# A change to a kernel

A Trainium2 kernel in raw Bass. Each change is traced through the code before it is run; then its result is given, and at the end why.

## The inputs

From the reference program:

~~~python
kernel_name = 'mk_audio_tower_d1_tok_audfeat2048_r4_5f5965'
~~~

The reference program's inputs, by name, type and shape:

~~~text
x: float32 [64, 250, 64]
L0_tok_W: float32 [1024, 512]
L0_tok_b: float32 [512]
L0_tok_g1: float32 [1024]
L0_tok_b1: float32 [1024]
L0_tok_g2: float32 [512]
L0_tok_b2: float32 [512]
L0_attn_Wq: float32 [512, 512]
L0_attn_Wk: float32 [512, 512]
L0_attn_Wv: float32 [512, 512]
L0_attn_Wo: float32 [512, 512]
L0_attn_gamma: float32 [32]
L0_attn_beta: float32 [32]
L0_ffn_gate_w: float32 [64, 512]
L0_ffn_w_gate: float32 [64, 512, 352]
L0_ffn_w_up: float32 [64, 512, 352]
L0_ffn_w_down: float32 [64, 352, 512]
L0_ffn_sw_gate: float32 [512, 704]
L0_ffn_sw_up: float32 [512, 704]
L0_ffn_sw_down: float32 [704, 512]
~~~

## The kernel

This version passes the check below. Parts that the changes do not touch are left out, as marked.

~~~python
from contextlib import ExitStack
import concourse.bass as bass
from concourse import mybir
ALU = mybir.AluOpType
ACT = mybir.ActivationFunctionType
AX = mybir.AxisListType
F32 = mybir.dt.float32
F16 = mybir.dt.float16
U32 = mybir.dt.uint32
P = 128
SEQ = 15
TILE = 8 * SEQ
EPS_TOK, EPS = 1e-6, 1e-5
TOP = 6
CAP = 64
BANK = 512
def build(nc, x, x_cols, w_tok, b_tok, gb1, g2, b2, wq_t, wk_t, wv_t, wo_t, gamma, beta, gate_t,
          w_gate, w_up, w_down, sw_gate, sw_up, sw_down, out):
    TOK, IN = x.shape
    HID = w_tok.shape[1]
    TILES = TOK // TILE
    KI, KH = IN // P, HID // P
    D = gamma.shape[0]
    HEADS = HID // D
    E, _, I = w_gate.shape
    IC = [(c * P, min(P, I - c * P)) for c in range(-(-I // P))]
    SI = sw_gate.shape[1]
    ROW = HID + E
    ALL = TOK + CAP
    EPAIRS = E // 2
    ROUND = 4
# ... lines 32 to 37 left out
    with ctx:
# ... lines 39 to 41 left out
        def sem(name, first=0):
            s = ctx.enter_context(nc.semaphore(name))
            start[name] = first
            return s
        def done(eng, s, n, each=1):
            eng.wait_ge(s, (n + 1) * each + start[s.name])
        def reusable(eng, s, n, depth):
            assert start[s.name] >= depth
            eng.wait_ge(s, n + 1 + start[s.name] - depth)
        def held(eng, s, value, carrier):
            eng.wait_ge(s, value)
            eng.sem_inc(carrier, 1)
        bank = [ctx.enter_context(nc.psum_tensor(f"bank{i}", [P, BANK], F32)) for i in range(8)]
# ... lines 55 to 58 left out
        logits = sb("logits", [TILE, TILES, E])
        ident = sb("ident", [P, P])
        FULL = I // P
# ... lines 62 to 73 left out
        RING = 2 * GU + WD
# ... lines 75 to 77 left out
        wt = wmem[:, 0:KI * HID].rearrange("p (c n) -> p c n", c=KI)
# ... lines 79 to 81 left out
        wq, wk, wv, wo = (attn_w(i) for i in range(4))
        assert KH * SI <= KI * HID and KH * SI + 2 * len(HC) * HID <= 3 * KH * HID
        swg = wmem[:, 0:KH * SI].rearrange("p (c n) -> p c n", c=KH)
        swu = wmem[:, KI * HID:KI * HID + KH * SI].rearrange("p (c n) -> p c n", c=KH)
# ... lines 86 to 88 left out
        ring1 = sb("ring1", [P, RING])
# ... lines 90 to 92 left out
        work = sb("work", [P, WORK])
        def carve(part, words):
            a = work_words[part]
            work_words[part] += words
            assert work_words[part] <= WORK, (part, work_words)
            return work[:, a:a + words]
        xT = carve(0, KI * TILE).rearrange("p (c q) -> p c q", c=KI)
        xin = carve(0, IN).rearrange("p (c q) -> p c q", c=KI)
# ... lines 101 to 104 left out
        qk = carve(0, 2 * HID)
        sq = carve(0, 2 * HID)
        zi = sq[:, 0:KH * TILE]
# ... lines 108 to 117 stand in the diff
        slots = carve(0, TOP * CAP // 2).bitcast(F16).rearrange("p (k s) -> p k s", k=TOP)
        chosen = carve(0, TOP * E // 2).bitcast(F16).rearrange("p (k e) -> p k e", k=TOP)
# ... lines 120 to 129 left out
        xgT = [carve(2, KH * P).rearrange("p (c q) -> p c q", c=KH) for _ in range(2)]
        act = [carve(2, I) for _ in range(2)]
        hT = [carve(2, len(IC) * P).rearrange("p (c q) -> p c q", c=len(IC)) for _ in range(2)]
        ys = [carve(2, HID) for _ in range(ROUND)]
# ... lines 134 to 142 left out
        gam = sb("gam", [P, D])
        nb = sb("nb", [TILE, 4])
        bet = sb("bet", [TILE, D])
        eps_tok = sb("eps_tok", [P, 1])
        eps = sb("eps", [P, 1])
# ... lines 148 to 151 left out
        st_x = sb("st_x", [TILE, 2, 6])
# ... lines 153 to 166 left out
        mask = sb("mask", [TILE, E], F16)
        before = sb("before", [TILE, E], F16)
        upper = sb("upper", [TILE, TILE], F16)
        ones_b = sb("ones_b", [TILE, TILE], F16)
        token_no = sb("token_no", [TILE, 1])
# ... lines 172 to 174 left out
        token = sb("token", [P, EPAIRS])
# ... lines 176 to 182 left out
        xT_in = sem("xT_in")
# ... lines 184 to 188 left out
        w_qk_in = [sem(f"w_qk_in{i}") for i in range(2)]
        w_v_in = sem("w_v_in")
        gam_in = sem("gam_in")
        qk_fold = [sem(f"qk_fold{i}") for i in range(2)]
        bet_ok = sem("bet_ok")
# ... lines 194 to 199 stand in the diff
        consts = sem("consts")
        consts_v = sem("consts_v")
        x_st = sem("x_st"); x_mv = sem("x_mv"); x_sd = sem("x_sd"); x_rs = sem("x_rs")
        h_mm = sem("h_mm", 1)
        h_add = sem("h_add", 1)
        h_st = sem("h_st"); h_mv = sem("h_mv"); h_sd = sem("h_sd"); h_rs = sem("h_rs")
        h_g = sem("h_g"); h_b = sem("h_b")
        a_st = sem("a_st"); a_mv = sem("a_mv"); a_sd = sem("a_sd"); a_rs = sem("a_rs")
        a_nb = sem("a_nb"); r_nb = sem("r_nb")
# ... lines 209 to 211 left out
        qkv_mm = sem("qkv_mm", 3)
# ... lines 213 to 220 left out
        s_sq = sem("s_sq", 4)
        s_ok = sem("s_ok")
        pv_mm = sem("pv_mm", 1)
        z_add = sem("z_add"); z_inv = sem("z_inv")
# ... lines 225 to 233 left out
        lg_ev = sem("lg_ev", 2)
        x2T_ev = sem("x2T_ev", 2)
        sw_in = sem("sw_in")
        zero_out = sem("zero_out")
        rt = sem("rt")
        place_mm = sem("place_mm")
        idx_mm = sem("idx_mm", 1)
        list_add = sem("list_add", 3)
        rt_exp = sem("rt_exp")
# ... lines 243 to 250 left out
        xg_tp = sem("xg_tp", 2)
        xg_ev = sem("xg_ev", 1)
        g_mm = sem("g_mm", 2)
        u_mm = sem("u_mm", 2)
        silu = sem("silu", 2)
        h_ok = sem("h_ok", 1)
        h_tp = sem("h_tp", 2)
        hT_ev = sem("hT_ev", 1)
        y_mm = sem("y_mm", 2)
        y_ev = sem("y_ev", 1)
        added = sem("added")
        added_all = sem("added_all", 4)
        sx_cp = sem("sx_cp")
        sgu_mm = sem("sgu_mm")
        s_silu = sem("s_silu")
        sh_ok = sem("sh_ok")
        sh_tp = sem("sh_tp", 2)
        shT_ev = sem("shT_ev", 1)
        sy_mm = sem("sy_mm", 1)
        sy_ev = sem("sy_ev", 1)
# ... lines 271 to 275 left out
        def tile_rows(a, t, c):
            return a[bass.ds(t * TILE, TILE), :].rearrange("t (c q) -> t c q", c=c)
        def columns_of_x(t):
            return x_cols[bass.ds(t * P, P), :].rearrange("p (c q) -> p c q", c=KI)
        gamma_row = gamma.rearrange("(a d) -> a d", a=1)
# ... lines 281 to 301 left out
        def load_again(sp, slot, pieces, pair, turn_no, freed_by=None):
# ... lines 303 to 315 left out
        def bcast_head(r):
            return r[:, :].unsqueeze(1).to_broadcast([TILE, HEADS, D])
        def per_head(s):
# ... lines 319 to 355 stand in the diff
                    done(sp, h_mm, t + 2)
                    sp.dma_start(xT, columns_of_x(t + 3)).then_inc(xT_in, 16)
                if rows:
                    done(sp, x_mv, t + 3)
                    sp.dma_start(xin[0:TILE], tile_rows(x, t + 4, KI)).then_inc(x_in, 16)
# ... lines 361 to 363 left out
                done(sp, x2_ok, t)
                sp.dma_start(table[bass.ds(t * TILE, TILE), 0:HID].rearrange("t (c q) -> t c q", c=KH),
# ... lines 366 to 371 stand in the diff
                dense_turn(t, True, True)
            dense_turn(TILES - 4, True, False)
            done(sp, h_mm, TILES - 1)
            sp.dma_start(swg, sw_gate.rearrange("(p c) n -> p c n", p=P)).then_inc(sw_in, 16)
# ... lines 376 to 378 left out
            sp.dma_start(swu, sw_up.rearrange("(p c) n -> p c n", p=P)).then_inc(sw_in, 16)
# ... lines 380 to 504 left out
        def _(act_):
# ... lines 506 to 509 left out
            def root(k, before, after, t, e):
                done(act_, before, t)
                nc.scalar.activation(sd[:, k:k + 1], mv[:, k, 1:2], ACT.Sqrt, bias=e[0:TILE, 0:1])\
                    .then_inc(after, 1)
# ... lines 514 to 517 left out
            def v_taken(t):
                done(act_, qkv_mm, 3 * t + 2)
                if not isinstance(t, int) or t:
                    done(act_, pv_mm, t - 1)
                nc.scalar.copy(vv[0:TILE, :], bank[6][0:TILE, :]).then_inc(v_ev, 1)
# ... lines 523 to 535 left out
            def x2_normed(t):
                done(act_, r_nb, t)
                reusable(act_, x2_tp, t, 1)
                if not isinstance(t, int) or t:
                    act_.wait_ge(x2_out, 16 * t)
                nc.scalar.activation(x2[0:TILE], row_of_h(t), ACT.Identity, bias=nb[:, 3:4], scale=rs[:, 3:4])\
                    .then_inc(x2_ok, 1)
# ... lines 543 to 550 left out
            def scores_squared(t, groups):
                for g in groups:
                    done(act_, s_mm, t * KH + g)
                    nc.scalar.activation(att[0:TILE, g, :], score_bank[g][0:TILE, 0:4 * TILE],
                                         ACT.Square, scale=float(D) ** -0.5).then_inc(s_sq, 1)
            def x2_turned(t):
                done(act_, x2_tp, t)
                reusable(act_, lg_mm, t, 1)
                nc.scalar.copy(x2_now, by_chunk(bank[3])).then_inc(x2_ev, 1)
            def x2_kept(t):
# ... lines 561 to 592 stand in the diff
            nc.scalar.activation(warm[:, :], eps[:, :], ACT.Sqrt)
# ... lines 594 to 635 stand in the diff
                nc.scalar.activation(s_a[0:TILE, h, :], bank[5][0:TILE, 0:SH], ACT.Silu).then_inc(s_silu, 1)
            def s_turned(t, h):
# ... lines 638 to 644 left out
                               bank[7][0:SH - full * P, full * TILE:(full + 1) * TILE]).then_inc(shT_ev, 1)
            def s_result(t):
# ... lines 647 to 652 stand in the diff
                first = isinstance(p, int) and r == 0
                if q == ROUND - 1 and not first:
# ... lines 655 to 662 left out
                elif q == 1:
                    s_turned(r, 0)
# ... lines 665 to 678 stand in the diff
                for q in range(ROUND):
# ... lines 680 to 683 left out
        def _(v):
            for s in (h_add, qk_v, q_ev, o_ok, list_add, h_ok, hT_ev):
                v.sem_inc(s, start[s.name])
            nc.vector.memset(eps_tok[:, :], EPS_TOK)
            nc.vector.memset(eps[:, :], EPS)
# ... lines 689 to 697 stand in the diff
                nc.vector.bn_aggr(mv[:, 0, :], st_x[:, :, :].rearrange("p a b -> p (a b)")).then_inc(x_mv, 1)
# ... lines 699 to 704 left out
            def inverse(k, t, s_sd, s_rs):
                done(v, s_sd, t)
                nc.vector.reciprocal(rs[:, k:k + 1], sd[:, k:k + 1]).then_inc(s_rs, 1)
                done(v, s_rs, t)
# ... lines 709 to 717 left out
            def token_row(t):
                done(v, h_mm, t)
                row = H[:, bass.ds(t, 1), :]
                nc.vector.scalar_tensor_tensor(row, bank[2][0:TILE, :].unsqueeze(1), rs[:, 0:1],
                                               b_row[0:TILE, :].unsqueeze(1), ALU.mult, ALU.add).then_inc(h_add, 1)
            def token_stats(t):
                norm_stats(1, t, h_add, h_st, h_mv)
# ... lines 725 to 733 left out
            def scale_and_bias(k, t, s_sd, s_rs, s_nb):
                inverse(k, t, s_sd, s_rs)
                nc.vector.tensor_scalar(nb[:, k:k + 1], mv[:, k, 0:1], rs[:, k:k + 1], -1.0, ALU.mult, ALU.mult)\
                    .then_inc(s_nb, 1)
            def a_stats(t):
                norm_stats(2, t, h_b, a_st, a_mv)
                scale_and_bias(2, t, a_sd, a_rs, a_nb)
            def q_turned(t):
                done(v, qk_tp, 2 * t)
                reusable(v, s_mm, 4 * t + 3, 4)
                nc.vector.tensor_copy(qT, bank[0][:, 0:4 * TILE].rearrange("p (g q) -> p g q", g=KH)).then_inc(q_ev, 1)
            def divided(t):
                done(v, pv_mm, t)
                reusable(v, o_ok, t, 1)
                nc.vector.tensor_scalar(zi, bank[0][:, 0:4 * TILE], EPS, None, ALU.add).then_inc(z_add, 1)
# ... lines 749 to 751 left out
                reusable(v, o_mm, t, 1)
# ... lines 753 to 759 stand in the diff
                    bank[4 + b][0:TILE, :].rearrange("p (h d) -> p h d", d=D),
                    bcast_head(bet), ALU.add).then_inc(qk_g, 1)
            def heads_folded(i, steps):
                w = (wq, wk)[i].rearrange("p c (h d) -> p (c h) d", d=D)
                if 0 in steps:
                    v.wait_ge(gam_in, 16)
                    v.wait_ge(w_qk_in[i], 16)
                    nc.vector.tensor_tensor(w, w, gam[:, :].unsqueeze(1).to_broadcast([P, KH * HEADS, D]), ALU.mult)\
                        .then_inc(qk_fold[i], 1)
# ... lines 769 to 774 stand in the diff
            def beta_centred():
                v.wait_ge(rows_in, 64)
                nc.vector.tensor_reduce(hvar[:, 0:1], bet[:, :], AX.X, ALU.add).then_inc(bet_ok, 1)
                v.wait_ge(bet_ok, 1)
                nc.vector.tensor_scalar(hvar[:, 0:1], hvar[:, 0:1], 1.0 / D, None, ALU.mult).then_inc(bet_ok, 1)
# ... lines 780 to 782 left out
            def qk_variance(t):
                done(v, qk_sq, 2 * t + 1)
                nc.vector.tensor_reduce(hvar[:, :], heads(sq), AX.X, ALU.add).then_inc(qk_v, 1)
            def qk_scaled(t):
                done(v, qk_sd, t)
                nc.vector.reciprocal(hsd[:, :], hsd[:, :]).then_inc(qk_r, 1)
                done(v, qk_r, t)
                nc.vector.tensor_tensor(heads(qk), heads(qk), per_head(hsd[:, :]), ALU.mult).then_inc(qk_ok, 1)
            def residual(t):
                done(v, o_mm, t)
                row = H[:, bass.ds(t, 1), :]
                nc.vector.tensor_tensor(row, bank[3][0:TILE, :].unsqueeze(1), row, ALU.add).then_inc(r_add, 1)
                norm_stats(3, t, r_add, r_st, r_mv)
            def routed(t, n):
                return RT_STEPS * t + n
            def route_mask(t):
# ... lines 799 to 811 left out
                v.wait_ge(rt, routed(t, 6))
                reusable(v, idx_mm, t, 1)
                nc.vector.tensor_tensor(chosen[0:TILE], expert_no[:, :].unsqueeze(1).to_broadcast([TILE, TOP, E]),
                                        bestf[:, 0:TOP].unsqueeze(2).to_broadcast([TILE, TOP, E]), ALU.is_equal)\
                    .then_inc(rt, 1)
                v.wait_ge(rt, routed(t, 7))
                nc.vector.tensor_reduce(mask[:, :], chosen[0:TILE].rearrange("p k e -> p e k"), AX.X, ALU.max)\
                    .then_inc(rt, 1)
# ... lines 820 to 839 stand in the diff
            def s_gated(t, h):
# ... lines 841 to 876 stand in the diff
                nc.vector.memset(out_half[CAP * h:CAP * h + CAP, :], float(h * ALL - 1))
            for a in range(2):
                ins = nc.vector.tensor_scalar(row_of[:, a, :], ident[0:2, a:a + 1].to_broadcast([2, P]),
# ... lines 880 to 926 stand in the diff
                .then_inc(ls, 1)
            v.wait_ge(ls, 1)
            nc.vector.tensor_tensor(row_f[:, :], row_f[:, :], token[:, :], ALU.add).then_inc(ls, 1)
            v.wait_ge(ls, 2)
            nc.vector.tensor_scalar(row_in[:, :], row_f[:, :], -1.0, None, ALU.add)
            nc.vector.tensor_scalar(row_out[:, :], row_f[:, :], out_half[:, 0:1], None, ALU.add).then_inc(ls, 1)
# ... lines 933 to 960 left out
            def expert_turn(q, p, r):
# ... lines 962 to 965 left out
                if q < 2 and (looped or r > 0):
                    s_gated(r, q)
                if q == 1 and (looped or 0 < r < TILES - 1):
                    columns_of(r + 1)
            for q in range(ROUND):
                take_list(q, q)
            s_gated(0, 1)
            columns_of(1)
            gated(0, 0, 0, True)
            for q in range(ROUND):
                expert_turn(q, q, 0)
            with v.Fori(1, ROUNDS - 2) as r:
# ... lines 978 to 982 left out
        def _(pe):
# ... lines 984 to 987 left out
            def turned(b, of, n=KH):
                for c in range(n):
                    ins = pe.transpose(b[:, c * TILE:(c + 1) * TILE], of[0:TILE, c, :], id_t)
                return ins
            def product(b, of, w, n=KH, cols=HID):
                for c in range(n):
                    ins = pe.matmul(b[0:TILE, 0:cols], of[:, c, :], w[:, c, :], start=(c == 0), stop=(c == n - 1))
# ... lines 995 to 1006 stand in the diff
            def a_columns(t):
                done(pe, a_ok, t)
                if not isinstance(t, int) or t >= 2:
                    done(pe, r_add, t - 2)
                elif t:
                    done(pe, a_ev, t - 1)
                turned(bank[3], a_n).then_inc(a_tp, 1)
            def routed(t, n):
# ... lines 1015 to 1029 stand in the diff
            def qkv(t, parts):
                if 0 in parts:
                    done(pe, a_ev, t)
                    reusable(pe, s_sq, t * KH + 3, 4)
                for b in parts:
# ... lines 1035 to 1037 left out
                        else:
                            pe.wait_ge(w_v_in, 16)
# ... lines 1040 to 1047 stand in the diff
                done(pe, q_ev, t)
                done(pe, k_ev, t)
                done(pe, v_ev, t)
                for g in range(KH):
                    for j in range(4):
                        rows = slice(D * j, D * j + D)
                        ins = pe.matmul(score_bank[j][0:TILE, g * TILE:(g + 1) * TILE], kT[rows, g, :],
                                        qT[rows, g, :], start=True, stop=True, skip_group_check=True,
                                        tile_position=(D * j, 0))
                        if g == KH - 1:
# ... lines 1058 to 1063 stand in the diff
                    for b in range(KH):
                        h = 4 * b + j
                        rhs = att[0:TILE, j, b * TILE:(b + 1) * TILE]
                        pe.matmul(bank[7][D * b:D * b + D, cols], vv[0:TILE, h * D:(h + 1) * D], rhs,
                                  start=(j == 0), stop=True, skip_group_check=True, tile_position=(0, D * b))
                        ins = pe.matmul(bank[0][D * b:D * b + D, cols], ones[:, :], rhs,
# ... lines 1070 to 1079 stand in the diff
                if not isinstance(t, int) or t + 2 < TILES:
                    done(pe, a_ev, t + 2)
                turned(bank[3], x2).then_inc(x2_tp, 1)
            def gate_logits(t):
# ... lines 1084 to 1100 stand in the diff
                for c, (a, w) in enumerate(HC):
                    ins = pe.transpose(bank[7][0:w, c * TILE:(c + 1) * TILE], s_a[0:TILE, h, a:a + w], id_t)
                ins.then_inc(sh_tp, 1)
            def s_down(t, h):
                done(pe, shT_ev, 2 * t + h)
                for c, (a, w) in enumerate(HC):
                    k = h * len(HC) + c
                    ins = pe.matmul(bank[5][0:TILE, :], s_hT[0:w, k, :], swd[0:w, k, :],
# ... lines 1109 to 1143 stand in the diff
                ins = pe.matmul(bank[2][0:2, :], gb[:, c, :], wt[:, c, :], start=(c == 0), stop=(c == KI - 1))
            ins.then_inc(sums_mm, 1)
            done(pe, sums_ev, 0)
            done(pe, row_ok, 0)
# ... lines 1148 to 1169 stand in the diff
                for c in range(KH):
                    ins = pe.transpose(bank[2][:, c * P:(c + 1) * P], xg[q][:, c * P:(c + 1) * P], ident[:, :])
                ins.then_inc(xg_tp, 1)
# ... lines 1173 to 1204 left out
            def expert_turn(q, p, r):
# ... lines 1206 to 1215 left out
                if q < ROUND - 1 and (looped or r > 0):
# ... lines 1217 to 1221 left out
                    else:
                        s_inner(r, 1)
                        s_down(r, 0)
                if looped:
# ... lines 1226 to 1240 stand in the diff
                for q in range(ROUND):
                    expert_turn(q, ROUND * r + q, r)
# ... lines 1243 to 1253 left out
    rows = x[:, :n * per, :].reshape(x.shape[0] * n, n_in)
# ... lines 1255 to 1278 left out
~~~

## The check

Each version is built for the chip and then run in the instruction-level simulator with its race detector on. The run must end, and the outputs must be finite and agree with the reference within bounds. A version can fail by a data race, a semaphore race, a deadlock, NaN or inf, wrong values, a read of memory that it has not written, or a refusal by the build. The simulator fills memory that was never written with NaN and refuses most reads of bytes that still belong to an earlier tile.

## Change 1, to the kernel above

~~~diff
--- before.py
+++ after.py
@@ -108,10 +108,13 @@
         sums = sq[0:2, 0:HID]
         row_of = sq[0:2, HID:HID + 2 * P].rearrange("p (a n) -> p a n", a=2)
         head_mean = sq[:, HID + 2 * P:HID + 2 * P + KH * HEADS]
-        att = carve(0, KH * 4 * TILE).rearrange("p (g n) -> p g n", g=KH)
+        att_mem = carve(0, KH * 4 * TILE)
+        att = att_mem.rearrange("p (g n) -> p g n", g=KH)
         vv = carve(0, HID)
         oT = carve(0, KH * TILE).rearrange("p (c q) -> p c q", c=KH)
         x2_now = oT
+        x_first = [xin, qk.rearrange("p (c q) -> p c q", c=KI), att_mem[:, 0:IN].rearrange("p (c q) -> p c q", c=KI)]
+        xT_first = [xT, ring1[:, 0:KI * TILE].rearrange("p (c q) -> p c q", c=KI)]
         b2r = carve(0, HID)
         g2r = carve(0, HID)
         b_row = carve(0, HID)
@@ -194,6 +197,8 @@
         w_o_in = sem("w_o_in")
         small_in = sem("small_in")
         rows_in = sem("rows_in")
+        x_first_in = [sem(f"x_first_in{i}") for i in range(3)]
+        xT_first_in = [sem(f"xT_first_in{i}") for i in range(2)]
         x_in = sem("x_in")
         carry_p = sem("carry_p")
         carry_v = sem("carry_v")
@@ -319,37 +324,38 @@
             return s.unsqueeze(2).to_broadcast([TILE, 2 * HEADS, D])
         RT_MASK, RT_PLACE, RT_ONE_HOT, RT_STEPS = 8, 9, 12, 13
         RT_CHOICE = 3
+        def place_bank(t):
+            return bank[2] if isinstance(t, int) and t + 4 >= TILES else bank[0]
+        def list_bank(t):
+            return bank[4] if isinstance(t, int) and t + 3 >= TILES else bank[7]
         LISTED = 3
         ZEROED = 16 * (2 + ALL // (2 * P))
         block = ctx.enter_context(nc.Block())
         @block.sync
         def _(sp):
-            sp.dma_start(xin[0:TILE], tile_rows(x, 0, KI)).then_inc(x_in, 16)
+            sp.dma_start(xin[0:TILE], tile_rows(x, 0, KI)).then_inc(x_first_in[0], 16)
             sp.dma_start(gb[:, :, :], gb1).then_inc(small_in, 16)
-            sp.dma_start(gam[:, :], gamma_row.to_broadcast([P, D])).then_inc(gam_in, 16)
-            for i, (w, s) in enumerate(((wq, wq_t), (wk, wk_t))):
-                sp.dma_start(w, s.rearrange("(p c) n -> p c n", p=P)).then_inc(w_qk_in[i], 16)
             for c in range(0, KI, 2):
                 sp.dma_start(wt[:, c:c + 2, :], w_tok[c * P:(c + 2) * P, :].rearrange("(c p) n -> p c n", p=P))\
                     .then_inc(w_tok_in[c // 2], 16)
-            sp.dma_start(xT, columns_of_x(0)).then_inc(xT_in, 16)
-            done(sp, x_mv, 0)
-            sp.dma_start(xin[0:TILE], tile_rows(x, 1, KI)).then_inc(x_in, 16)
+            sp.dma_start(xT, columns_of_x(0)).then_inc(xT_first_in[0], 16)
+            sp.dma_start(x_first[1][0:TILE], tile_rows(x, 1, KI)).then_inc(x_first_in[1], 16)
             sp.dma_start(b_row[0:TILE, :], b_tok.to_broadcast([TILE, HID])).then_inc(rows_in, 16)
+            sp.dma_start(gam[:, :], gamma_row.to_broadcast([P, D])).then_inc(gam_in, 16)
+            sp.dma_start(wq, wq_t.rearrange("(p c) n -> p c n", p=P)).then_inc(w_qk_in[0], 16)
+            sp.dma_start(xT_first[1], columns_of_x(1)).then_inc(xT_first_in[1], 16)
             sp.dma_start(g2r[0:TILE, :], g2.to_broadcast([TILE, HID])).then_inc(rows_in, 16)
             sp.dma_start(b2r[0:TILE, :], b2.to_broadcast([TILE, HID])).then_inc(rows_in, 16)
             sp.dma_start(bet[:, :], beta_row.to_broadcast([TILE, D])).then_inc(rows_in, 16)
+            sp.dma_start(wk, wk_t.rearrange("(p c) n -> p c n", p=P)).then_inc(w_qk_in[1], 16)
             sp.dma_start(wv, wv_t.rearrange("(p c) n -> p c n", p=P)).then_inc(w_v_in, 16)
+            sp.dma_start(x_first[2][0:TILE], tile_rows(x, 2, KI)).then_inc(x_first_in[2], 16)
             done(sp, h_mm, 0)
-            sp.dma_start(xT, columns_of_x(1)).then_inc(xT_in, 16)
-            done(sp, x_mv, 1)
-            sp.dma_start(xin[0:TILE], tile_rows(x, 2, KI)).then_inc(x_in, 16)
+            sp.dma_start(xT, columns_of_x(2)).then_inc(xT_in, 16)
+            done(sp, x_mv, 0)
+            sp.dma_start(xin[0:TILE], tile_rows(x, 3, KI)).then_inc(x_in, 16)
             sp.dma_start(wo, wo_t.rearrange("(c p) n -> p c n", p=P)).then_inc(w_o_in, 16)
             sp.dma_start(gt[:, :, :], gate_t.rearrange("(p c) n -> p c n", p=P)).then_inc(w_o_in, 16)
-            done(sp, h_mm, 1)
-            sp.dma_start(xT, columns_of_x(2)).then_inc(xT_in, 16)
-            done(sp, x_mv, 2)
-            sp.dma_start(xin[0:TILE], tile_rows(x, 3, KI)).then_inc(x_in, 16)
             load_pair(sp, 0, 0)
             def dense_turn(t, columns, rows):
                 if columns:
@@ -366,6 +372,7 @@
                              x2[0:TILE]).then_inc(x2_out, 16)
             dense_turn(0, True, True)
             sp.wait_ge(zero_out, ZEROED)
+            done(sp, h_mm, 1)
             load_pair(sp, 1, 1)
             piece(sp, 2, 0, 2)
             with sp.Fori(1, TILES - 4) as t:
@@ -561,32 +568,33 @@
                 nc.scalar.copy(X2T[:, :, bass.ds(t * TILE, TILE)], by_chunk(bank[3])).then_inc(x2T_ev, 1)
             def logits_taken(t):
                 done(act_, lg_mm, t)
+                if not isinstance(t, int) or t:
+                    act_.wait_ge(rt, RT_STEPS * (t - 1) + RT_CHOICE)
                 nc.scalar.copy(logits_now[:, :], bank[3][0:TILE, 0:E]).then_inc(lg_ev, 1)
-            def dense_turn(t, first=False, last=False, columns=True, rows=True):
+            def dense_turn(t, first=False, columns=True, rows=True, more=True):
                 k_turned(t)
+                scores_squared(t, range(KH))
+                if rows:
+                    root(0, x_mv, x_sd, t + 3, eps_tok)
                 if not first:
                     x2_turned(t - 1)
                     x2_kept(t - 1)
-                scores_squared(t, (0,))
-                if not first:
                     logits_taken(t - 1)
-                scores_squared(t, (1, 2, 3))
-                if rows:
-                    root(0, x_mv, x_sd, t + 3, eps_tok)
                 if columns:
                     root(1, h_mv, h_sd, t + 2, eps_tok)
-                if not last:
+                if more:
                     qk_squared(t + 1)
                 if columns:
                     root(2, a_mv, a_sd, t + 2, eps)
-                if not last:
+                if more:
                     qk_root(t + 1)
                 if columns:
                     a_normed(t + 2)
+                if not more:
+                    return
                 root(3, r_mv, r_sd, t, eps)
                 x2_normed(t)
-                if not last:
-                    v_taken(t + 1)
+                v_taken(t + 1)
                 if columns:
                     a_turned(t + 2)
             act_.wait_ge(consts_v, 1)
@@ -594,42 +602,26 @@
             root(0, x_mv, x_sd, 0, eps_tok)
             done(act_, sums_mm, 0)
             nc.scalar.copy(sums[:, :], bank[2][0:2, :]).then_inc(sums_ev, 1)
-            root(0, x_mv, x_sd, 1, eps_tok)
             root(1, h_mv, h_sd, 0, eps_tok)
             root(2, a_mv, a_sd, 0, eps)
             a_normed(0)
             a_turned(0)
+            root(0, x_mv, x_sd, 1, eps_tok)
+            root(1, h_mv, h_sd, 1, eps_tok)
             root(0, x_mv, x_sd, 2, eps_tok)
-            root(1, h_mv, h_sd, 1, eps_tok)
             qk_squared(0)
+            v_taken(0)
             root(2, a_mv, a_sd, 1, eps)
             qk_root(0)
             a_normed(1)
-            v_taken(0)
             a_turned(1)
             dense_turn(0, first=True)
-            with act_.Fori(1, TILES - 3) as t:
+            dense_turn(1)
+            with act_.Fori(2, TILES - 3) as t:
                 dense_turn(t)
             dense_turn(TILES - 3, rows=False)
             dense_turn(TILES - 2, columns=False, rows=False)
-            dense_turn(TILES - 1, last=True, columns=False, rows=False)
-            x2_turned(TILES - 1)
-            x2_kept(TILES - 1)
-            logits_taken(TILES - 1)
-            act_.wait_ge(rt, (TILES - 1) * RT_STEPS + RT_CHOICE)
-            nc.scalar.activation(logits[:, :, :], logits[:, :, :], ACT.Exp).then_inc(rt_exp, 1)
-            def turned(q, pair):
-                done(act_, xg_tp, pair)
-                reusable(act_, u_mm, pair, 2)
-                nc.scalar.copy(xgT[q % 2], bank[2][:, :].rearrange("p (c q) -> p c q", c=KH)).then_inc(xg_ev, 1)
-            def gated(q, pair):
-                done(act_, g_mm, pair)
-                reusable(act_, h_tp, pair, 2)
-                nc.scalar.activation(act[q % 2], bank[0][:, 0:I], ACT.Silu).then_inc(silu, 1)
-            def result(q, pair):
-                done(act_, y_mm, pair)
-                reusable(act_, added_all, pair, ROUND)
-                nc.scalar.copy(ys[q], bank[4][:, :]).then_inc(y_ev, 1)
+            dense_turn(TILES - 1, columns=False, rows=False, more=False)
             def s_gated(t, h):
                 done(act_, sgu_mm, 2 * t + h)
                 reusable(act_, sh_tp, 2 * t + h, 2)
@@ -647,6 +639,30 @@
                 done(act_, sy_mm, t)
                 reusable(act_, s_added, t, 1)
                 nc.scalar.copy(s_y[0:TILE, :], bank[5][0:TILE, :]).then_inc(sy_ev, 1)
+            s_gated(0, 0)
+            root(3, r_mv, r_sd, TILES - 1, eps)
+            x2_normed(TILES - 1)
+            s_turned(0, 0)
+            x2_turned(TILES - 1)
+            x2_kept(TILES - 1)
+            s_gated(0, 1)
+            logits_taken(TILES - 1)
+            act_.wait_ge(rt, (TILES - 1) * RT_STEPS + RT_CHOICE)
+            nc.scalar.activation(logits[:, :, :], logits[:, :, :], ACT.Exp).then_inc(rt_exp, 1)
+            s_turned(0, 1)
+            s_result(0)
+            def turned(q, pair):
+                done(act_, xg_tp, pair)
+                reusable(act_, u_mm, pair, 2)
+                nc.scalar.copy(xgT[q % 2], bank[2][:, :].rearrange("p (c q) -> p c q", c=KH)).then_inc(xg_ev, 1)
+            def gated(q, pair):
+                done(act_, g_mm, pair)
+                reusable(act_, h_tp, pair, 2)
+                nc.scalar.activation(act[q % 2], bank[0][:, 0:I], ACT.Silu).then_inc(silu, 1)
+            def result(q, pair):
+                done(act_, y_mm, pair)
+                reusable(act_, added_all, pair, ROUND)
+                nc.scalar.copy(ys[q], bank[4][:, :]).then_inc(y_ev, 1)
             def expert_turn(q, p, r):
                 if not isinstance(p, int) or p + 1 < EPAIRS:
                     gated(q + 1, p + 1)
@@ -665,14 +681,9 @@
                     s_gated(r, 1)
                 elif q == 2:
                     s_turned(r, 1)
-            s_gated(0, 0)
-            s_turned(0, 0)
-            s_gated(0, 1)
             turned(0, 0)
-            s_turned(0, 1)
             gated(0, 0)
             turned(1, 1)
-            s_result(0)
             for q in range(ROUND):
                 expert_turn(q, q, 0)
             with act_.Fori(1, ROUNDS - 1) as r:
@@ -689,9 +700,13 @@
             nc.vector.memset(ones[:, :], 1.0)
             nc.vector.memset(ones_b[:, :], 1.0).then_inc(consts_v, 1)
             def patch_stats(t):
-                held(v, x_in, 16 * t + 16, carry_v)
+                if isinstance(t, int) and t < 3:
+                    v.wait_ge(x_first_in[t], 16)
+                else:
+                    held(v, x_in, 16 * (t - 3) + 16, carry_v)
+                of = x_first[t] if isinstance(t, int) and t < 3 else xin
                 for b in range(2):
-                    ins = nc.vector.bn_stats(st_x[:, b, :], xin[0:TILE, b * KI // 2:(b + 1) * KI // 2, :]
+                    ins = nc.vector.bn_stats(st_x[:, b, :], of[0:TILE, b * KI // 2:(b + 1) * KI // 2, :]
                                              .rearrange("p c q -> p (c q)"))
                 ins.then_inc(x_st, 1)
                 held(v, x_st, t + 1, carry_v)
@@ -753,7 +768,7 @@
                 nc.vector.tensor_tensor(oT.rearrange("p c q -> p (c q)"), bank[7][:, 0:4 * TILE], zi, ALU.mult)\
                     .then_inc(o_ok, 1)
             def with_beta(t, b):
-                done(v, qkv_mm, 3 * t + b)
+                done(v, qkv_mm, 2 if isinstance(t, int) and t == 0 and b else 3 * t + b)
                 reusable(v, qk_tp, 2 * t + b, 2)
                 nc.vector.tensor_tensor(
                     qk[0:TILE, b * HID:(b + 1) * HID].rearrange("p (h d) -> p h d", d=D),
@@ -769,6 +784,7 @@
                 if 1 in steps:
                     v.wait_ge(qk_fold[i], 1)
                     nc.vector.tensor_reduce(head_mean, w, AX.X, ALU.add).then_inc(qk_fold[i], 1)
+                if 2 in steps:
                     v.wait_ge(qk_fold[i], 2)
                     nc.vector.scalar_tensor_tensor(w, head_mean.unsqueeze(2).to_broadcast([P, KH * HEADS, D]), -1.0 / D, w,
                                                    ALU.mult, ALU.add).then_inc(qk_fold[i], 1)
@@ -820,20 +836,23 @@
             def route_place(t):
                 done(v, place_mm, t)
                 nc.vector.tensor_tensor(placed[0:TILE], chosen[0:TILE],
-                                        bank[3][0:TILE, 0:E].unsqueeze(1).to_broadcast([TILE, TOP, E]), ALU.mult)\
+                                        place_bank(t)[0:TILE, 0:E].unsqueeze(1).to_broadcast([TILE, TOP, E]), ALU.mult)\
                     .then_inc(rt, 1)
                 nc.vector.tensor_tensor(before[:, :], before[:, :], mask[:, :], ALU.add).then_inc(rt, 1)
-                v.wait_ge(rt, routed(t, RT_PLACE))
+            def route_slots(t):
+                held(v, rt, routed(t, RT_PLACE), carry_v)
                 nc.vector.tensor_reduce(chosen_place[:, :], placed[0:TILE], AX.X, ALU.add).then_inc(rt, 1)
-                v.wait_ge(rt, routed(t, RT_PLACE + 2))
+                held(v, rt, routed(t, RT_PLACE + 2), carry_v)
                 for n in range(TOP):
                     ins = nc.vector.tensor_scalar(slots[0:TILE, n, :], expert_no[:, :], chosen_place[:, n:n + 1],
                                                   token_no[:, 0:1], ALU.is_equal, ALU.mult)
                 ins.then_inc(rt, 1)
+                held(v, rt, routed(t, RT_ONE_HOT), carry_v)
+                nc.vector.tensor_scalar(token_no[:, :], token_no[:, :], float(TILE), None, ALU.add).then_inc(rt, 1)
             def route_list(t):
                 done(v, idx_mm, t)
-                nc.vector.tensor_tensor(token[:, :], token[:, :], bank[0][:, 0:EPAIRS], ALU.add).then_inc(list_add, 1)
-                nc.vector.tensor_scalar(token_no[:, :], token_no[:, :], float(TILE), None, ALU.add).then_inc(rt, 1)
+                nc.vector.tensor_tensor(token[:, :], token[:, :], list_bank(t)[:, 0:EPAIRS], ALU.add)\
+                    .then_inc(list_add, 1)
             def columns_of(t):
                 done(v, h_mm, TILES - 1)
                 nc.vector.tensor_copy(s_x, X2T[:, :, bass.ds(t * TILE, TILE)]).then_inc(sx_cp, 1)
@@ -841,36 +860,61 @@
                 done(v, s_silu, 2 * t + h)
                 nc.vector.tensor_tensor(s_a[0:TILE, h, :], s_a[0:TILE, h, :], bank[6][0:TILE, 0:SH], ALU.mult)\
                     .then_inc(sh_ok, 1)
-            def dense_turn(t, first=False, last=False, columns=True, rows=True):
+            def dense_turn(t, rows=True, route=True, lists=True):
                 q_turned(t)
+                if lists:
+                    route_slots(t - 3)
                 if rows:
                     patch_stats(t + 3)
-                if last:
-                    columns_of(0)
-                if not first:
-                    route_mask(t - 1)
-                    route_place(t - 1)
-                if columns:
-                    token_row(t + 2)
-                    token_stats(t + 2)
+                if route:
+                    route_mask(t - 2)
+                if lists:
+                    route_list(t - 3)
+                token_row(t + 2)
+                token_stats(t + 2)
                 if rows:
                     inverse(0, t + 3, x_sd, x_rs)
                 divided(t)
-                if not last:
-                    with_beta(t + 1, 0)
-                if columns:
-                    token_norm(t + 2)
-                if not last:
-                    with_beta(t + 1, 1)
-                if columns:
-                    a_stats(t + 2)
-                if not last:
-                    qk_variance(t + 1)
-                    qk_scaled(t + 1)
+                with_beta(t + 1, 0)
+                token_norm(t + 2)
+                with_beta(t + 1, 1)
+                a_stats(t + 2)
+                if route:
+                    route_place(t - 2)
+                qk_variance(t + 1)
+                qk_scaled(t + 1)
                 residual(t)
                 scale_and_bias(3, t, r_sd, r_rs, r_nb)
-                if not first:
-                    route_list(t - 1)
+            def last_turns():
+                t = TILES - 2
+                q_turned(t)
+                route_slots(t - 3)
+                route_mask(t - 2)
+                route_list(t - 3)
+                divided(t)
+                route_place(t - 2)
+                with_beta(t + 1, 0)
+                route_slots(t - 2)
+                with_beta(t + 1, 1)
+                columns_of(0)
+                qk_variance(t + 1)
+                qk_scaled(t + 1)
+                residual(t)
+                scale_and_bias(3, t, r_sd, r_rs, r_nb)
+                route_list(t - 2)
+                t = TILES - 1
+                q_turned(t)
+                route_mask(t - 2)
+                divided(t)
+                route_place(t - 2)
+                s_gated(0, 0)
+                route_slots(t - 2)
+                route_mask(t - 1)
+                route_list(t - 2)
+                residual(t)
+                scale_and_bias(3, t, r_sd, r_rs, r_nb)
+                route_place(t - 1)
+                route_slots(t - 1)
             patch_stats(0)
             v.wait_ge(consts, 2)
             for h in range(2):
@@ -880,47 +924,51 @@
                                               (1.0 / IN, 1.0)[a], None, ALU.mult)
             ins.then_inc(row_ok, 1)
             inverse(0, 0, x_sd, x_rs)
-            heads_folded(0, (0, 1))
-            patch_stats(1)
-            heads_folded(1, (0,))
             w_folded()
-            beta_centred()
+            heads_folded(0, (0,))
             v.wait_ge(w_fold, KI + 1)
             token_row(0)
             token_stats(0)
+            heads_folded(0, (1,))
             token_norm(0)
             a_stats(0)
+            heads_folded(0, (2,))
+            patch_stats(1)
+            beta_centred()
             inverse(0, 1, x_sd, x_rs)
-            heads_folded(1, (1,))
-            patch_stats(2)
             token_row(1)
             token_stats(1)
-            inverse(0, 2, x_sd, x_rs)
+            heads_folded(1, (0, 1, 2))
             with_beta(0, 0)
+            patch_stats(2)
             token_norm(1)
             with_beta(0, 1)
+            inverse(0, 2, x_sd, x_rs)
             a_stats(1)
             qk_variance(0)
             qk_scaled(0)
             v.wait_ge(consts, 7)
             nc.vector.tensor_scalar(empty_row[CAP:P, :], empty_row[CAP:P, :], float(-CAP), None, ALU.add)
-            dense_turn(0, first=True)
-            with v.Fori(1, TILES - 3) as t:
+            dense_turn(0, route=False, lists=False)
+            dense_turn(1, route=False, lists=False)
+            dense_turn(2, lists=False)
+            with v.Fori(3, TILES - 3) as t:
                 dense_turn(t)
             dense_turn(TILES - 3, rows=False)
-            dense_turn(TILES - 2, columns=False, rows=False)
-            dense_turn(TILES - 1, last=True, columns=False, rows=False)
+            last_turns()
             by_tile = [TILE, TILES, E]
+            s_gated(0, 1)
             route_mask(TILES - 1)
+            route_list(TILES - 2)
+            route_place(TILES - 1)
             v.wait_ge(rt_exp, 1)
             nc.vector.tensor_reduce(rowsum[:, :], logits[:, :, :], AX.X, ALU.add).then_inc(sc, 1)
             v.wait_ge(sc, 1)
             nc.vector.reciprocal(rowsum[:, :], rowsum[:, :]).then_inc(sc, 1)
-            route_place(TILES - 1)
-            s_gated(0, 0)
             v.wait_ge(sc, 2)
             nc.vector.tensor_tensor(logits[:, :, :], logits[:, :, :], rowsum[:, :].unsqueeze(2).to_broadcast(by_tile),
                                     ALU.mult).then_inc(sc, 1)
+            route_slots(TILES - 1)
             route_list(TILES - 1)
             done(v, list_add, TILES - 1)
             nc.vector.tensor_scalar(row_f[:, :], token[:, :], 0.0, empty_row[:, 0:1], ALU.is_equal, ALU.mult)\
@@ -995,12 +1043,16 @@
                 return ins
             def tokens(t, chunks=(0, KI)):
                 if chunks[0] == 0:
-                    pe.wait_ge(xT_in, 16 * t + 16)
+                    if isinstance(t, int) and t < 2:
+                        pe.wait_ge(xT_first_in[t], 16)
+                    else:
+                        pe.wait_ge(xT_in, 16 * (t - 2) + 16)
                     reusable(pe, h_add, t, 1)
                 for c in range(*chunks):
                     if isinstance(t, int) and t == 0:
                         done(pe, w_fold, c)
-                    ins = pe.matmul(bank[2][0:TILE, :], xT[:, c, :], wt[:, c, :], start=(c == 0), stop=(c == KI - 1),
+                    of = xT_first[t] if isinstance(t, int) and t < 2 else xT
+                    ins = pe.matmul(bank[2][0:TILE, :], of[:, c, :], wt[:, c, :], start=(c == 0), stop=(c == KI - 1),
                                     skip_group_check=True)
                 if chunks[1] == KI:
                     ins.then_inc(h_mm, 1)
@@ -1015,15 +1067,24 @@
                 return RT_STEPS * t + n
             def queue_places(t):
                 pe.wait_ge(rt, routed(t, RT_MASK))
-                pe.matmul(bank[3][0:TILE, 0:E], upper[:, :], mask[:, :], start=True, stop=False)
-                pe.matmul(bank[3][0:TILE, 0:E], ones_b[:, :], before[:, :], start=False, stop=True)\
-                    .then_inc(place_mm, 1)
+                if isinstance(t, int) and t + 4 >= TILES:
+                    done(pe, h_add, TILES - 1)
+                else:
+                    done(pe, z_add, t + 2)
+                b = place_bank(t)
+                pe.matmul(b[0:TILE, 0:E], upper[:, :], mask[:, :], start=True, stop=False)
+                pe.matmul(b[0:TILE, 0:E], ones_b[:, :], before[:, :], start=False, stop=True).then_inc(place_mm, 1)
             def slot_lists(t):
                 pe.wait_ge(rt, routed(t, RT_ONE_HOT))
+                if isinstance(t, int) and t + 3 == TILES:
+                    done(pe, s_sq, TILES * KH - 1)
+                if isinstance(t, int) and t + 3 > TILES:
+                    done(pe, list_add, t - 1)
+                b = list_bank(t)
                 by_half = chosen[0:TILE].rearrange("p k (a h) -> p h k a", h=2)
                 for n in range(TOP):
                     for h in range(2):
-                        ins = pe.matmul(bank[0][CAP * h:CAP * h + CAP, 0:EPAIRS], slots[0:TILE, n, :], by_half[:, h, n, :],
+                        ins = pe.matmul(b[CAP * h:CAP * h + CAP, 0:EPAIRS], slots[0:TILE, n, :], by_half[:, h, n, :],
                                         start=(n == 0), stop=(n == TOP - 1), skip_group_check=True,
                                         tile_position=(0, CAP * h))
                 ins.then_inc(idx_mm, 1)
@@ -1040,8 +1101,8 @@
                     product(bank[4 + b], aT, (wq, wk, wv)[b]).then_inc(qkv_mm, 1)
             def qk_columns(t):
                 done(pe, qk_ok, t)
-                if not isinstance(t, int) or t >= 2:
-                    done(pe, list_add, t - 2)
+                if not isinstance(t, int) or t >= 3:
+                    pe.wait_ge(rt, routed(t - 3, RT_PLACE))
                 turned(bank[0], qk[:, 0:HID].rearrange("p (c q) -> p c q", c=KH)).then_inc(qk_tp, 1)
                 turned(bank[1], qk[:, HID:2 * HID].rearrange("p (c q) -> p c q", c=KH)).then_inc(qk_tp, 1)
             def scores(t):
@@ -1058,6 +1119,8 @@
                             ins.then_inc(s_mm, 1)
             def heads_sums(t):
                 reusable(pe, o_ok, t, 1)
+                if not isinstance(t, int) or t >= 3:
+                    done(pe, list_add, t - 3)
                 for j in range(4):
                     done(pe, s_ok, t * KH + j)
                     cols = slice(j * TILE, (j + 1) * TILE)
@@ -1070,10 +1133,10 @@
                                         start=(j == 0), stop=True, skip_group_check=True,
                                         tile_position=(0, D * b))
                 ins.then_inc(pv_mm, 1)
-            def attention_out(t, first=False):
+            def attention_out(t):
                 done(pe, o_ok, t)
-                if not first:
-                    pe.wait_ge(rt, routed(t - 1, RT_PLACE))
+                if not isinstance(t, int) or t:
+                    done(pe, lg_ev, t - 1)
                 product(bank[3], oT, wo).then_inc(o_mm, 1)
             def x2_columns(t):
                 done(pe, x2_ok, t)
@@ -1084,17 +1147,20 @@
                 done(pe, x2_ev, t)
                 done(pe, x2T_ev, t)
                 product(bank[3], x2_now, gt, cols=E).then_inc(lg_mm, 1)
-            def s_gate_up(t, h):
-                if h == 0:
-                    done(pe, sx_cp, t)
-                    reusable(pe, sy_ev, t, 1)
-                else:
-                    done(pe, sh_ok, 2 * t)
-                for b, w in ((5, swg), (6, swu)):
+            def s_gate_up(t, h, parts=(0, 1)):
+                if 0 in parts:
+                    if h == 0:
+                        done(pe, sx_cp, t)
+                        reusable(pe, sy_ev, t, 1)
+                    else:
+                        done(pe, sh_ok, 2 * t)
+                for part in parts:
+                    b, w = ((5, swg), (6, swu))[part]
                     for c in range(KH):
                         ins = pe.matmul(bank[b][0:TILE, 0:SH], s_x[:, c, :], w[:, c, h * SH:(h + 1) * SH],
                                         start=(c == 0), stop=(c == KH - 1))
-                ins.then_inc(sgu_mm, 1)
+                if 1 in parts:
+                    ins.then_inc(sgu_mm, 1)
             def s_inner(t, h):
                 done(pe, sh_ok, 2 * t + h)
                 reusable(pe, shT_ev, 2 * t + h, 1)
@@ -1109,35 +1175,68 @@
                                     start=(k == 0), stop=(k == 2 * len(HC) - 1))
                 if h:
                     ins.then_inc(sy_mm, 1)
-            def dense_turn(t, first=False, last=False, columns=True):
+            def dense_turn(t, first=False, product_too=True, route=True, lists=True):
+                def part(a, b):
+                    if product_too:
+                        tokens(t + 2, (a, b))
                 qk_columns(t)
+                part(0, 2)
+                scores(t)
+                if lists:
+                    slot_lists(t - 3)
+                part(2, 4)
                 if not first:
                     x2_columns(t - 1)
-                scores(t)
+                part(4, 6)
                 if not first:
                     gate_logits(t - 1)
-                if columns:
-                    tokens(t + 2, (0, KI // 2))
-                if not first:
-                    queue_places(t - 1)
-                if columns:
-                    tokens(t + 2, (KI // 2, KI))
+                part(6, KI)
                 heads_sums(t)
-                if not last:
-                    qkv(t + 1, (0, 1))
-                else:
-                    done(pe, s_sq, TILES * KH - 1)
-                    pe.wait_ge(sw_in, 96)
-                    s_gate_up(0, 0)
+                qkv(t + 1, (0, 1))
+                if route:
+                    queue_places(t - 2)
                 if first:
                     pe.wait_ge(w_o_in, 32)
-                attention_out(t, first)
-                if not last:
-                    qkv(t + 1, (2,))
-                if columns:
-                    a_columns(t + 2)
-                if not first:
-                    slot_lists(t - 1)
+                attention_out(t)
+                qkv(t + 1, (2,))
+                a_columns(t + 2)
+            def last_turns():
+                t = TILES - 2
+                qk_columns(t)
+                scores(t)
+                slot_lists(t - 3)
+                x2_columns(t - 1)
+                gate_logits(t - 1)
+                heads_sums(t)
+                qkv(t + 1, (0, 1))
+                queue_places(t - 2)
+                attention_out(t)
+                slot_lists(t - 2)
+                qkv(t + 1, (2,))
+                t = TILES - 1
+                qk_columns(t)
+                scores(t)
+                x2_columns(t - 1)
+                gate_logits(t - 1)
+                heads_sums(t)
+                done(pe, s_sq, TILES * KH - 1)
+                pe.wait_ge(sw_in, 96)
+                s_gate_up(0, 0)
+                queue_places(t - 2)
+                attention_out(t)
+                slot_lists(t - 2)
+                s_inner(0, 0)
+                queue_places(t - 1)
+                s_gate_up(0, 1, (0,))
+                x2_columns(t)
+                s_gate_up(0, 1, (1,))
+                gate_logits(t)
+                slot_lists(t - 1)
+                s_inner(0, 1)
+                s_down(0, 0)
+                queue_places(t)
+                s_down(0, 1)
+                slot_lists(t)
             pe.wait_ge(small_in, 16)
             for c in range(KI):
                 pe.wait_ge(w_tok_in[c // 2], 16)
@@ -1148,22 +1247,21 @@
             for a in range(2):
                 pe.matmul(bank[3 + a][:, :], row_of[:, a, :], sums[:, :], start=True, stop=True).then_inc(rows_mm, 1)
             tokens(0)
-            tokens(1, (0, KI // 2))
+            tokens(1)
             a_columns(0)
             done(pe, w_fold, KI)
             qkv(0, (0,))
-            tokens(1, (KI // 2, KI))
-            qkv(0, (1, 2))
+            qkv(0, (2,))
+            tokens(2, (0, 2))
+            qkv(0, (1,))
+            tokens(2, (2, KI))
             a_columns(1)
-            dense_turn(0, first=True)
-            with pe.Fori(1, TILES - 2) as t:
+            dense_turn(0, first=True, product_too=False, route=False, lists=False)
+            dense_turn(1, route=False, lists=False)
+            dense_turn(2, lists=False)
+            with pe.Fori(3, TILES - 2) as t:
                 dense_turn(t)
-            dense_turn(TILES - 2, columns=False)
-            dense_turn(TILES - 1, last=True, columns=False)
-            x2_columns(TILES - 1)
-            gate_logits(TILES - 1)
-            queue_places(TILES - 1)
-            slot_lists(TILES - 1)
+            last_turns()
             def rows(q, pair, r):
                 pe.wait_ge(xg_in[q], 16 * r + 16)
                 reusable(pe, xg_ev, pair, 1)
@@ -1226,15 +1324,10 @@
                     down(q, p, (q + 1) % 2, 2 * r + (q - 1) // 2)
                 else:
                     down(q, p, *slot_no_of(p))
-            s_inner(0, 0)
-            s_gate_up(0, 1)
             pe.wait_ge(ls, LISTED)
             rows(0, 0, 0)
-            s_inner(0, 1)
             gate_up(0, 0, 0, 0)
             rows(1, 1, 0)
-            s_down(0, 0)
-            s_down(0, 1)
             for q in range(ROUND):
                 expert_turn(q, q, 0)
             with pe.Fori(1, ROUNDS - 1) as r:
~~~

### Trace

1. Hunks in order.
- Carves: `att_mem`, `x_first` (xin, qk, att), `xT_first` (xT, head of ring1).
- Semaphores: `x_first_in`, `xT_first_in`.
- SP: three patch tiles and two column tiles loaded at once; `place_bank`, `list_bank`; `done(sp, h_mm, 1)` before slot 1 loads.
- ACT: `dense_turn` reordered, `logits_taken` waits on `rt`, the tail calls `s_gated`, `s_turned`, `s_result` for tile 0 earlier.
- Vector: `patch_stats` sources, `with_beta` count, fold split in three, routing split over later turns, `last_turns`, new prologue, two new `s_gated` calls for tile 0.
- PE: sources of `tokens`, banks of routing products, split `s_gate_up`, `last_turns`, new prologue.

2. Input counts. xT: tile 2 is the first `xT_in`, and the wait is `16 * (t - 2) + 16` = 16. SP turn 0 adds tile 3, wait 32. xin: tile 3 is the first `x_in`, wait 16; tile 4 waits 32. Both agree. Tile 2 overwrites xT after `done(sp, h_mm, 0)`, and xin is refilled after `x_mv` 0. Closed.

3. Does a borrowed buffer get overwritten early? `with_beta(0, 0)` writes qk after `patch_stats(1)`, whose statistics are waited through `held(v, x_st, ...)`. att is first written by `scores_squared(0)`, after `root(0, x_mv, x_sd, 2, eps_tok)` on ACT. ring1 is loaded by `load_pair(sp, 1, 1)` after `done(sp, h_mm, 1)`. The zero-fill source behind `zero_out` is left out, so whether it shares ring1 cannot be told.

4. Prologue. PE runs q, v, then k of tile 0, so the k result is the third increment; `with_beta(0, 1)` waits index 2 and `v_taken(0)` also waits index 2. Both get what they need. `tokens(2, (0, 2))` needs `h_add` of tile 1, made by `token_row(1)` before any wait on k. No cycle.

5. Routing counts. Per tile `rt` rises 8 in the mask, 2 in place, 3 in slots (reduce 11, one-hot 12, token number 13). In turn t the vector order is slots(t-3), mask(t-2), list(t-3), place(t-2): with t=3, slots(0) ends at 13, mask(1) at 21, place(1) at 23. With T for TILES, the tail runs slots(T-5), mask/place/slots(T-4), then T-3, T-2, T-1 in sequence. Counts hold.

6. Routing banks. `queue_places(t-2)` writes bank 0 after `z_add` t; the next `qk_columns(t+1)` waits `rt` at 13(t-2)+9, after the read. `slot_lists(t-3)` writes bank 7 after PE passed `o_ok` t-1 in `attention_out`; `heads_sums(t)` waits `list_add` t-3. The last four place on bank 2 after `h_add` T-1, and the last three list on bank 4 after the final `s_sq`. Closed.

7. Logits and bank 3. `logits_taken(t-1)` waits for choice of mask(t-2), which needs only `lg_ev` t-2 from the prior ACT turn. `attention_out(t)` waits `lg_ev` t-1 before reusing bank 3. Closed.

8. Tail deadlock? ACT: `s_gated(0, 0)`, root 3, `x2_normed`, `s_turned(0, 0)`, `x2_turned`, `s_gated(0, 1)`, logits. PE: `s_gate_up(0, 0)`, ..., `s_inner(0, 0)`, `queue_places(T-2)`, half of `s_gate_up(0, 1)`, `x2_columns`, the other half, `gate_logits`. Vector supplies `sh_ok` 1 from `s_gated(0, 0)` before slots(T-3), then mask(T-2) and the residual. Each wait has a producer earlier in its own or another queue. No cycle.

9. Are the moved shared-expert calls each made once? ACT: old `s_gated(0, 0)`, `s_turned`, `s_gated(0, 1)`, `s_result(0)` are removed and re-added once. PE: old `s_inner(0, 0)`, `s_gate_up(0, 1)`, `s_inner(0, 1)`, `s_down` are removed and re-added once. Vector: `s_gated(0, 0)` is moved into `last_turns`, and `s_gated(0, 1)` is added after `by_tile = [TILE, TILES, E]`. The old vector code, after `take_list(q, q)`, has

`s_gated(0, 1)`
`columns_of(1)`
`gated(0, 0, 0, True)`

Those lines lie beyond the hunk `@@ -880,47 +924,51 @@`, which ends at old line 926; the next hunk begins at 995, in PE code. Nothing removes them. The vector engine therefore runs `s_gated(0, 1)` twice.

10. Does the second call wait for anything? `done(v, s_silu, 1)` is already met, so it multiplies `s_a[0:TILE, 1, :]` by bank 6 again and does `.then_inc(sh_ok, 1)`. Is it too late to spoil tile 0? PE's `s_inner(0, 1)` precedes `slot_lists(T-1)`, whose `idx_mm` the vector waits for in `route_list(TILES - 1)` before `take_list`. Tile 0 was consumed, so its value survives.

11. The count does not. `sh_ok` starts at 0 and should stand at 2 after tile 0; it stands at 3. `s_inner(1, 0)` does `done(pe, sh_ok, 2)`, that is `>= 3`, meant to be the product of tile 1, half 0. It is met before ACT's Silu and the vector product write `s_a[:, 0, :]`. `s_gate_up(1, 0)` waits only `sx_cp`, and `s_gate_up(1, 1)` waits the same `sh_ok` 3, so it may write banks 5 and 6 while ACT reads bank 5 and the vector reads bank 6. The Trainium skill's PSUM page says two engines on one bank and quadrant must be kept apart by a semaphore.

12. Could another wait save it? PE's order of expert transposes and `h_ok` waits is partly left out (old 1173 to 1221), so an incidental ordering cannot be excluded. Yet the only printed wait that carries the product of half h to PE is `sh_ok`, and for every later tile it is one short. For r in the loop, PE sees `2r + 1` satisfied by the previous tile's last product.

13. Forecast. Input reuse, routing and the tail order close. The leftover `s_gated(0, 1)` puts `sh_ok` one ahead from tile 1 on; the first consequence is PE touching `s_a` or banks 5 and 6 without order against ACT and the vector engine. A data race is expected first; wrong values are the weaker alternative.

Verdict before the run: it fails with a data race (chance of passing: 6 in 100).

### Result

The version failed with a data race.

~~~text
RaceCondition: Single-core race (core 0)
READ(work) without proper synchronization with prior op WRITE(work) which is DVE instruction #459, but this READ is only synchronized with DVE instructions through #458.
Prior Instruction I-2412 : DVE TensorTensor wait:S[s_silu]>=R[DVE_tmp_2409] out=[dt.float32@work_set+480:[[11712, 120], [1, 352]]] in=[dt.float32@work_set+480:[[11712, 120], [1, 352]], dt.float32@bank6_set:[[512, 120], [1, 352]]] op=AluOpType.mult  update:S[sh_ok]++1
Current Instruction I-3924 :  PE Matmult wait:S[shT_ev]>=R[PE_tmp_3920] out=[dt.float32@bank7_set:[[512, 128], [1, 120]]] in=[dt.float32@ident_set:[[128, 120], [1, 120]], dt.float32@work_set+480:[[11712, 120], [1, 128]]] start_tensor_calc=True stop_tensor_calc=True is_transpose=True tile_size=(128, 128) tile_position=(0, 0) 
~~~

## Trying a fix

Steps 9 to 11 found this fault. I-2412 is a looped `s_gated`, DVE #459, writing `s_a`; I-3924 is the `s_inner` transpose, ordered only through #458. Its `sh_ok` wait was met one count early. The repair must drop the duplicate `s_gated(0, 1)` left before `columns_of(1)`.

~~~diff
--- before.py
+++ after.py
@@ -1018,5 +1018,4 @@
             for q in range(ROUND):
                 take_list(q, q)
-            s_gated(0, 1)
             columns_of(1)
             gated(0, 0, 0, True)
~~~

With one product per half, `sh_ok` stands at 2 after tile 0, and `s_inner(1, 0)` waits for the third, the right one. `columns_of(1)` still follows the earlier `s_gated(0, 1)`, whose `s_silu` wait comes after PE's last read of `s_x` for tile 0, so no new hazard arises there. The remaining risk is a later fault in the expert rounds, partly left out, that this race hid; the rounds otherwise keep their old order. Chance of passing: 88 in 100.

The patched version passed the check.

The run confirms that deleting the call ends the reported race, and this check finds no later fault; the patched version was not run on a chip. That I-2412 is "a looped `s_gated`" is inferred from its register-held wait, which names no tile or half. The patch cures the fault, adds no order and gives up no part of the change. Deleting the added earlier call instead was not tried. By the printed order it would deadlock: PE runs `queue_places(TILES - 1)` after `s_inner(0, 1)`, which waits for the second `sh_ok`, while the vector engine waits for `place_mm` in `route_place(TILES - 1)` before it reaches the late call.

## Why change 1 failed

The rule comes from the code: a completion count stands for one particular product only while each product raises it once. Before the change the late vector call was the only one for its half, so the count was right. The Trainium skill's architecture page says engines synchronise only through semaphores, so a chip could also read a half that is not yet gated (not run).

The trace in hindsight. Steps 9 to 11 decided it.

Step 11 is false in "`s_gate_up(1, 0)` waits only `sx_cp`": it also has `reusable(pe, sy_ev, t, 1)`, a wait for 2, which is tile 0's `s_result`. The conclusion stands, since neither wait covers tile 1's product.

Step 12's doubt about an incidental order is settled for the reported pair: the checker found none. Step 11's second hazard, banks 5 and 6 through `s_gate_up(1, 1)`, was not reported; it hangs on the same count, which the patched version restores.

Step 7 leaned on mostly left-out `route_mask` lines, and step 3 left the zero-fill source open; the patched version passed with both unchanged.

To carry over. When a call that increments a semaphore is moved, check that the old call is gone even where the diff prints no hunk, and recount the increments before the first later wait on that semaphore.
